# A change to a kernel

A Trainium2 kernel in raw Bass. Each change is traced through the code before it is run; then its result is given, and at the end why.

## The kernel

This version passes the check below. Parts that the changes do not touch are left out, as marked.

~~~python
from contextlib import ExitStack
import concourse.bass as bass
from concourse import mybir
ALU = mybir.AluOpType
ACT = mybir.ActivationFunctionType
AX = mybir.AxisListType
F32 = mybir.dt.float32
F32R = mybir.dt.float32r
U32 = mybir.dt.uint32
P = 128
BLK = 512
TPB = BLK // P
EPS = 1e-5
def build_kernel(nc, d, out):
    S, D = d["L0_attn_h_t"].shape[1:]
    NT = S // P
    NB = S // BLK
    C = d["L0_attn_W_DQ"].shape[1]
    H = d["L0_attn_W_QR"].shape[1] // C
    DK = d["L0_attn_W_UQ"].shape[1] // H
    C1 = C + 1
    KW = 2 * C
    SCALE = float(DK + C) ** -0.5
    assert D == P and DK == P and NT == 16 and H == 8 and C == 32
    ctx = ExitStack()
    with ctx:
        def sb(name, shape, dt=F32):
            return ctx.enter_context(nc.sbuf_tensor(name, shape, dt))
        def sem(name):
            return ctx.enter_context(nc.semaphore(name))
        ps = ctx.enter_context(nc.psum_tensor("ps", [P, 8, BLK], F32))
        X = sb("X", [P, NT, D])
        ident = sb("ident", [P, P])
        ones_row = sb("ones_row", [1, P])
        mhalf = sb("mhalf", [P, TPB])
        E = d["L0_ffn_gate_w"].shape[0]
        BN = d["L0_ffn_down_w"].shape[1]
        A = d["L1_attn_W_anchor"].shape[0]
        H1 = d["L1_attn_W_out"].shape[1] // A
        HP = H1 // 2
        M1 = d["L1_ffn_w_g"].shape[2]
        CH = E * M1 // P
        assert E == 8 and 2 * BN == P and 2 * A == P and E * M1 == CH * P
        gate0 = sb("gate0", [E, D])
        down0 = sb("down0", [P, E, D])
        down0_b = sb("down0_b", [P, E])
        up0 = sb("up0", [P, E, BN])
        up0_b = sb("up0_b", [E, D])
# ... lines 49 to 58 stand in the diff
        vare = sb("vare", [P, 2, TPB])
        ua = sb("ua", [P, NT, H * C])
        ld_l0, ld_l1a, ld_l1f = sem("ld_l0"), sem("ld_l1a"), sem("ld_l1f")
        attn = ctx.enter_context(ExitStack())
        def sb(name, shape, dt=F32, stack=attn):
            return stack.enter_context(nc.sbuf_tensor(name, shape, dt))
# ... lines 65 to 67 left out
        key1 = sb("key1", [P, S], F32R)
        key2 = sb("key2", [P, S], F32R)
        cq = sb("cq", [P, S], F32R)
# ... lines 71 to 76 left out
        def sb(name, shape, dt=F32, stack=folding):
            return stack.enter_context(nc.sbuf_tensor(name, shape, dt))
# ... lines 79 to 94 left out
        hn = sb("hn", [P, NT, D])
        hT = sb("hT", [P, NB, BLK])
# ... lines 97 to 102 left out
        s_const = sem("s_const")
# ... lines 104 to 107 left out
        s_g_ps, s_g, s_gb = sem("s_g_ps"), sem("s_g"), sem("s_gb")
# ... lines 109 to 111 left out
        s_khi, s_chi, s_klo, s_clo, s_k2 = sem("s_khi"), sem("s_chi"), sem("s_klo"), sem("s_clo"), sem("s_k2")
        s_sq_ps, s_sqe, s_sqd = sem("s_sq_ps"), sem("s_sqe"), sem("s_sqd")
        HD = H * DK
        with nc.Block() as block:
            @block.sync
            def _(sp):
                x_v = d["L0_attn_h_t"].rearrange("a (t p) d -> p (a t) d", p=P)
                for b in range(NB):
                    sp.dma_start(X[:, b * TPB:(b + 1) * TPB, :], x_v[:, b * TPB:(b + 1) * TPB, :]).then_inc(ld_x[b], 16)
                sp.wait_ge(ld_p, 16 * 7)
                sp.wait_ge(ld_w, 16 * 10)
                for r in (0, BN):
                    sp.dma_start(down0[r:r + BN, :, :], d["L0_ffn_down_w"].rearrange("e c d -> c e d")).then_inc(ld_l0, 16)
                    with nc.allow_non_contiguous_dma("8 x 64 words"):
                        sp.dma_start(down0_b[r:r + BN, :], d["L0_ffn_down_b"].rearrange("e c -> c e")).then_inc(ld_l0, 16)
                sp.dma_start(gate0[:, :], d["L0_ffn_gate_w"]).then_inc(ld_l0, 16)
                sp.dma_start(up0[:, :, :], d["L0_ffn_up_w"].rearrange("e d c -> d e c")).then_inc(ld_l0, 16)
                sp.dma_start(up0_b[:, :], d["L0_ffn_up_b"]).then_inc(ld_l0, 16)
# ... lines 130 to 136 stand in the diff
            def _(act):
                def load(dst, src, signal):
                    act.dma_start(dst, src).then_inc(signal, 16)
                def row(name):
                    return d[name].rearrange("(a n) -> a n", a=1)
                def col(name):
                    return d[name].rearrange("(n a) -> n a", a=1)
                for n, name in enumerate(("DKV", "KR", "DQ")):
                    load(w_kc[:, n * C:(n + 1) * C], d[f"L0_attn_W_{name}"], ld_p)
                    load(b_kc[n * C:(n + 1) * C, :], col(f"L0_attn_b_{name}"), ld_p)
                load(b_v[:, :], row("L0_attn_b_DKV").to_broadcast([P, C]), ld_p)
# ... lines 148 to 154 left out
                def keys(b):
                    cols = slice(b * BLK, (b + 1) * BLK)
                    act.wait_ge(s_proj, b + 1)
                    act.activation(key1[0:KW, cols], ps[0:KW, 4 + b % 2, :], ACT.Identity, bias=b_kc[0:KW, :]).then_inc(s_khi, 1)
                    act.activation(cq[KW:KW + C, cols], ps[KW:KW + C, 4 + b % 2, :], ACT.Identity,
                                   bias=b_kc[KW:KW + C, :]).then_inc(s_chi, 1)
# ... lines 161 to 166 left out
                for j, t in enumerate((uqT, ukT, uvT)):
                    act.wait_ge(s_wT_ps, j + 1)
                    act.copy(t[:, :, :], ps[:, j, 0:H * C1].rearrange("p (h c) -> p h c", h=H)).then_inc(s_wT, 1)
# ... lines 170 to 172 left out
                for r, n in ((0, C1), (64, C)):
                    for c0 in (0, 64):
                        act.copy(wa[r:r + n, 0:H, c0:c0 + C], a_ps[0:n, :, 0:C]).then_inc(s_a, 1)
                    act.copy(va[r:r + n, 0:H], a_ps[0:n, :, C:C1].rearrange("p h c -> p (h c)")).then_inc(s_a, 1)
                act.wait_ge(s_wa, 4)
                act.wait_ge(s_a, 6)
                act.copy(va_hi[:, :], va[:, :]).then_inc(s_wah, 1)
                act.copy(wa_hi[:, :, :], wa[:, :, :]).then_inc(s_wah, 1)
                keys(3)
                act.wait_ge(s_g_ps, 1)
                act.copy(g_w[:, :, :], ps[:, 0, 0:2 * D].rearrange("p (m n) -> p m n", m=2)).then_inc(s_g, 1)
# ... lines 184 to 189 stand in the diff
                def step(ins):
                    ins.then_inc(s_const, 1)
                    done[0] += 1
                    pool.wait_ge(s_const, done[0])
                def rstd_of(b):
# ... lines 195 to 197 left out
                    pool.tensor_scalar(vare[:, b % 2, :], mv[:, b % 2, :, 1], EPS, None, ALU.add).then_inc(s_ve, 1)
# ... lines 199 to 222 left out
            def _(dve):
# ... lines 224 to 245 left out
                def keys_lo(b):
                    cols = slice(b * BLK, (b + 1) * BLK)
# ... lines 248 to 281 left out
            def _(pe):
# ... lines 283 to 318 left out
                last.then_inc(s_g_ps, 1)
                for h in range(H):
                    last = pe.matmul(ps[0:1, 1, 0:D], uvT[:, h, C:C1], w_o[:, h, :], start=(h == 0), stop=(h == H - 1))
                last.then_inc(s_g_ps, 1)
                pe.wait_ge(s_wal, 1)
                for b in range(NB):
                    pe.wait_ge(s_clo, b + 1)
                    if b < 2:
                        pe.wait_ge(s_klo, b + 3)
                        pe.wait_ge(s_clo, b + 3)
                    else:
                        pe.wait_ge(s_sqe, b - 1)
# ... lines 331 to 336 stand in the diff
        p32 = sb("p32", [P, 2, 2 * BLK])
        p_hi = sb("p_hi", [P, 4, 2 * BLK], F32R)
        p_lo = sb("p_lo", [P, 4, 2 * BLK], F32R)
        mx = sb("mx", [P, 2, TPB, 2])
        nmx = sb("nmx", [P, 2, TPB], F32R)
        ident_r = sb("ident_r", [P, P], F32R)
        u_sb = sb("u_sb", [2 * C + 1, BLK])
        rden = sb("rden", [P, TPB])
        PAIRS = NT // 2
# ... lines 346 to 352 stand in the diff
        s_sc, s_exp, s_phi, s_pv = sem("s_sc"), sem("s_exp"), sem("s_phi"), sem("s_pv")
        s_plo, s_plo_pool = sem("s_plo"), sem("s_plo_pool")
        s_usb, s_utps, s_rden, s_ut = sem("s_usb"), sem("s_utps"), sem("s_rden"), sem("s_ut")
        sc_ps = [ps[:, 0:2, :], ps[:, 2:4, :]]
        def chunk_of(h, k, slot):
# ... lines 358 to 365 left out
        with nc.Block() as block:
            @block.gpsimd
            def _(pool):
                def weights(h):
                    for part, w in enumerate((wa_hi, wa_lo)):
                        pool.tensor_copy(w_head[:, part, :], w[:, bass.ds(h, 1), :].rearrange("p a c -> p (a c)")).then_inc(s_wh, 1)
                def low(g, b4):
                    pool.wait_ge(s_phi, g + 1)
                    pool.tensor_tensor(p_lo[:, b4, :], p32[:, b4 % 2, :], p_hi[:, b4, :].bitcast(F32),
                                       ALU.subtract).then_inc(s_plo_pool, 1)
                def head(h):
                    for k in range(NB):
                        for p in ON_POOL:
                            low(PAIRS * (4 * h + k) + p, p % 4)
                        if k == 1:
# ... lines 381 to 386 stand in the diff
            @block.tensor
            def _(pe):
                def query(n, k, head):
                    bank = 7 - k % 2
                    pe.wait_ge(s_wh, 2 * (head + 1))
                    cols = cq[:, k * BLK:(k + 1) * BLK]
                    pe.matmul(ps[:, bank, :], w_head[:, 0, :], cols, start=True, stop=False)
                    pe.matmul(ps[:, bank, :], w_head[:, 1, :], cols, start=False, stop=True).then_inc(s_qps, 1)
                def rows(n, k, c, first=False):
# ... lines 396 to 399 left out
                    i, half = c // 2, c % 2
# ... lines 401 to 405 left out
                def shift(n, k):
                    bank = 6 + k % 2
# ... lines 408 to 438 left out
                def head(h, h0):
                    for k in range(NB):
                        n = 4 * h + k
                        for slot in range(PAIRS):
# ... lines 443 to 452 left out
                            for j in range(2):
                                cols = slice((2 * slot + j) * P, (2 * slot + j + 1) * P)
# ... lines 455 to 485 left out
            def _(act):
# ... lines 487 to 500 left out
                def head(h, h0):
                    for k in range(NB):
                        n = 4 * h + k
                        for slot in range(PAIRS):
# ... lines 505 to 523 left out
                            act.activation(p32[:, slot % 2, :], sc_ps[slot % 2].rearrange("p a n -> p (a n)"), ACT.Exp,
                                           scale=SCALE).then_inc(s_exp, 1)
# ... lines 526 to 540 left out
            def _(dve):
# ... lines 542 to 576 left out
                dve.tensor_copy(ident_r[:, :], ident[:, :]).then_inc(s_idr, 1)
# ... lines 578 to 589 left out
                normalise(NBLK - 1, 3, H - 1)
        attn.close()
        def sb(name, shape, dt=F32):
            return ctx.enter_context(nc.sbuf_tensor(name, shape, dt))
# ... lines 594 to 600 stand in the diff
        w_hi = [sb(f"w_hi{n}", [P, E * M1], F32R) for n in range(3)]
        w_lo = [sb(f"w_lo{n}", [P, E * M1], F32R) for n in range(3)]
        gate1_hi = sb("gate1_hi", [P, E], F32R)
        gate1_lo = sb("gate1_lo", [P, E], F32R)
# ... lines 605 to 616 stand in the diff
            s = {n: sem(f"s_{tag}_{n}") for n in names}
            def on_vector_stats(dve, b):
                wait_x(dve, b)
                for i in range(TPB):
                    dve.bn_stats(stats[:, b % 2, i, :], X[:, TPB * b + i, :]).then_inc(s["st"], 1)
# ... lines 622 to 624 left out
            def on_gpsimd(pool, b):
                pool.wait_ge(s["mv"], TPB * (b + 1))
                if b >= 2:
                    pool.wait_ge(s["hn"], TPB * (b - 1))
                pool.tensor_scalar(vare[:, b % 2, :], mv[:, b % 2, :, 1], EPS, None, ALU.add).then_inc(s["ve"], 1)
                pool.wait_ge(s["ve"], b + 1)
                pool.tensor_tensor(rstd[:, b % 2, :], vare[:, b % 2, :], mhalf[:, :], ALU.pow).then_inc(s["rstd"], 1)
            def on_vector(dve, b):
                dve.wait_ge(s["rstd"], b + 1)
                for i in range(TPB):
                    t = TPB * b + i
                    dve.tensor_scalar(hn[:, t, :], X[:, t, :], mv[:, b % 2, i, 0:1], rstd[:, b % 2, i:i + 1],
                                      ALU.subtract, ALU.mult).then_inc(s["hn"], 1)
            def on_tensor(pe, b, bank):
                pe.wait_ge(s["hn"], TPB * (b + 1))
                for i in range(TPB):
                    last = pe.transpose(ps[:, bank, i * P:(i + 1) * P], hn[:, TPB * b + i, :], ident[:, :])
# ... lines 642 to 668 stand in the diff
            def _(sp):
                for n, name in enumerate(("w_g", "w_u")):
                    sp.dma_start(w_raw[n][:, :].rearrange("p (e m) -> p e m", e=E),
                                 d[f"L1_ffn_{name}"].rearrange("e d m -> d e m")).then_inc(ld_l1f, 16)
                sp.dma_start(w_raw[2][:, :].rearrange("p (c n) -> p c n", c=CH),
                             d["L1_ffn_w_d"].rearrange("e m d -> (e m) d").rearrange("(c p) d -> p c d", p=P)).then_inc(ld_l1f, 16)
# ... lines 675 to 771 stand in the diff
        g1 = sb("g1", [1, 8])
        coef = sb("coef", [P, 4, E])
        pick = sb("pick", [P, E])
        gb = sb("gb", [E, P])
        tmp_d = sb("tmp_d", [P, D, E])
        tmp_u = sb("tmp_u", [P, 2, BN, E])
        tmp_b = sb("tmp_b", [P, E])
        sel_d = sb("sel_d", [P, D])
        sel_u = sb("sel_u", [P, P])
        sel_b = sb("sel_b", [P, 1])
# ... lines 782 to 788 stand in the diff
        LOGIT, EXPD, PROB, TOP, IDX, OH0, OH1, CW0, CW1, GW = range(10)
# ... lines 790 to 810 stand in the diff
                    if b < NB:
# ... lines 812 to 861 stand in the diff
            def _(dve):
                done = [0]
                def step(ins):
# ... lines 865 to 872 stand in the diff
                step(dve.max(g8[:, TOP, :], g8[:, PROB, :]))
                step(dve.max_index(gi[:, :], g8[:, TOP, :], g8[:, PROB, :]))
                step(dve.tensor_copy(g8[:, IDX, :], gi[:, :]))
                step(dve.tensor_scalar(g8[:, OH0, :], iota8[0:1, :], g8[:, IDX, 0:1], None, ALU.is_equal))
                step(dve.tensor_scalar(g8[:, OH1, :], iota8[0:1, :], g8[:, IDX, 1:2], None, ALU.is_equal))
                step(dve.tensor_scalar(g1[:, 3:4], g8[:, TOP, 0:1], g8[:, TOP, 1:2], 1e-8, ALU.add, ALU.add))
                step(dve.reciprocal(g1[:, 4:5], g1[:, 3:4]))
                step(dve.tensor_scalar(g1[:, 5:7], g8[:, TOP, 0:2], g1[:, 4:5], None, ALU.mult))
                step(dve.tensor_scalar(g8[:, CW0, :], g8[:, OH0, :], g1[:, 5:6], None, ALU.mult))
                step(dve.tensor_scalar(g8[:, CW1, :], g8[:, OH1, :], g1[:, 6:7], None, ALU.mult))
                step(dve.tensor_tensor(g8[:, GW, :], g8[:, CW0, :], g8[:, CW1, :], ALU.add))
                dve.wait_ge(s_cfd, 3)
                dve.tensor_tensor(tmp_d[:, :, :], down0[:, :, :].rearrange("p e d -> p d e"),
# ... lines 886 to 900 stand in the diff
                    ln1_norm(dve, b)
                    if b >= 1:
                        ln1_lo(dve, b - 1, 4 + (b - 1) % 2)
                ln1_lo(dve, NB - 1, 4 + (NB - 1) % 2)
        early.close()
        late = ctx.enter_context(ExitStack())
        def sb(name, shape, dt=F32):
            return late.enter_context(nc.sbuf_tensor(name, shape, dt))
        pT = sb("pT", [P, HP, S])
        cen = emb[:, :, :].rearrange("p (b t) d -> p b (t d)", b=2).rearrange("p b (h a) -> p b h a", a=A)
        prb = ua[:, 0:NT // 2, :].rearrange("p (b t) d -> p b (t d)", b=2).rearrange("p b (h a) -> p b h a", a=A)
        nrm = sb("nrm", [P, 3, H1, A])
# ... lines 913 to 915 left out
        yT, zz = w_out, w_oT
        asum = sb("asum", [P, 4, HP])
        apart = sb("apart", [P, HP, NT])
        SCALE1 = float(A) ** -0.5
# ... lines 920 to 926 stand in the diff
            def _(pe):
                for t in range(NT + 2):
                    if t < NT:
                        if t >= 2:
                            pe.wait_ge(s_cen, t - 1)
                        for x, (h_part, w_part) in enumerate(((hT_hi, w_a_hi), (hT_hi, w_a_lo), (hT_lo, w_a_hi))):
# ... lines 933 to 936 left out
                    if t >= 2:
# ... lines 938 to 940 left out
                        for m in range(2):
                            if u >= 1:
                                pe.wait_ge(s_pT, HP * (u - 1) + 4 * (m + 1))
# ... lines 944 to 950 left out
                pe.wait_ge(s_yT, 2)
                for h in range(H1):
                    rows = slice((h % 2) * A, (h % 2 + 1) * A)
                    hp = h // 2
                    last = pe.matmul(ps[rows, hp // 4, (hp % 4) * P:(hp % 4 + 1) * P], yT[:, h * A:(h + 1) * A], w_v[:, h, :],
                                     start=True, stop=True)
                last.then_inc(s_z_ps, 1)
                pe.wait_ge(s_z, 2)
                for b in range(NB):
                    if b >= 2:
                        pe.wait_ge(s_x3, b - 1)
# ... lines 962 to 969 stand in the diff
                            pe.wait_ge(ln2["lo"], b - 2)
                        ln2_pe(pe, b - 1, 4 + (b - 1) % 2)
                pe.wait_ge(ln2["lo"], 2)
                ln2_pe(pe, 3, 5)
            @block.scalar
            def _(act):
                for t in range(NT + 2):
                    if t < NT:
# ... lines 978 to 980 left out
                        act.activation(prb[:, t % 2], cen[:, t % 2], ACT.Exp, scale=SCALE1).then_inc(s_pr, 1)
                    if t >= 2:
                        u = t - 2
                        for m in range(2):
                            act.wait_ge(s_pT_ps, 2 * u + m + 1)
                            for q in range(4):
                                act.activation(pT[:, 4 * m + q, u * P:(u + 1) * P], ps[:, 6 + m, q * P:(q + 1) * P],
                                               ACT.Copy, accum_out=apart[:, 4 * m + q, u:u + 1]).then_inc(s_pT, 1)
                act.wait_ge(s_y_ps, NT)
                for m in range(2):
                    act.copy(yT[:, m * BLK:(m + 1) * BLK], ps[:, 4 + m, :]).then_inc(s_yT, 1)
                for b in range(NB):
# ... lines 993 to 998 stand in the diff
                        pool.wait_ge(s_y_ps, t - 2)
                    pool.tensor_tensor(nrm[:, t % 3, :, :], prb[:, t % 2],
                                       trec[:, t % 2, :].unsqueeze(2).to_broadcast([P, H1, A]), ALU.mult).then_inc(s_nr, 1)
                for b in range(NB):
                    ln2_pool(pool, b)
            @block.vector
            def _(dve):
                for t in range(NT + 1):
                    if t < NT:
                        sc = ps[:, 2 * (t % 2):2 * (t % 2) + 2, :].rearrange("p m (h a) -> p (m h) a", a=A)
                        dve.wait_ge(s_ls, t + 1)
                        dve.tensor_reduce(tmax[:, t % 2, :], sc, AX.X, ALU.max).then_inc(s_tm, 1)
# ... lines 1011 to 1013 left out
                        dve.tensor_tensor(cen[:, t % 2], sc, tmax[:, t % 2, :].unsqueeze(2).to_broadcast([P, H1, A]),
                                          ALU.subtract).then_inc(s_cen, 1)
# ... lines 1016 to 1023 left out
                dve.wait_ge(s_pT, HP * NT)
                dve.tensor_reduce(asum[:, 0, :], apart[:, :, :], AX.X, ALU.add).then_inc(s_as, 1)
                dve.wait_ge(s_as, 1)
                dve.reciprocal(asum[:, 1, :], asum[:, 0, :]).then_inc(s_as, 1)
                dve.wait_ge(s_as, 2)
                dve.tensor_scalar(asum[:, 2, :], asum[:, 1, :], FMAX, None, ALU.is_le).then_inc(s_as, 1)
                dve.wait_ge(s_as, 3)
                dve.scalar_tensor_tensor(out=asum[:, 3, :], in0=asum[:, 1, :], scalar=FMAX, in1=asum[:, 2, :],
                                         op0=ALU.min, op1=ALU.mult).then_inc(s_as, 1)
                dve.wait_ge(s_as, 4)
                dve.wait_ge(s_z_ps, 1)
                for m in range(2):
                    dve.tensor_tensor(zz[:, 4 * m:4 * (m + 1), :], ps[:, m, :].rearrange("p (h n) -> p h n", h=4),
# ... lines 1037 to 1042 stand in the diff
                    ln2_norm(dve, b)
                    if b >= 1:
                        ln2_lo(dve, b - 1, 4 + (b - 1) % 2)
                ln2_lo(dve, NB - 1, 5)
        late.close()
        def sb(name, shape, dt=F32):
            return ctx.enter_context(nc.sbuf_tensor(name, shape, dt))
        sc1 = sb("sc1", [P, NT, E])
        top1 = sb("top1", [P, NT, E])
        idx1 = sb("idx1", [P, NT, E], U32)
        idf1 = sb("idf1", [P, NT, E])
        pd = sb("pd", [P, 4, NT])
# ... lines 1055 to 1073 left out
        with nc.Block() as block:
# ... lines 1075 to 1094 left out
            def _(pe):
# ... lines 1096 to 1105 left out
                for t in range(NT):
                    cols = slice(t * P, (t + 1) * P)
# ... lines 1108 to 1112 left out
                for n in range(NS + DLAG):
                    if n < NS:
                        b, c = n // CH, n % CH
                        cols, part = slice(b * BLK, (b + 1) * BLK), slice(c * P, (c + 1) * P)
# ... lines 1117 to 1153 left out
            def _(act):
# ... lines 1155 to 1166 left out
                for b in range(NB):
                    cols = slice(b * BLK, (b + 1) * BLK)
# ... lines 1169 to 1186 left out
            def _(dve):
                done = [0]
                def step(ins):
                    ins.then_inc(s_d1, 1)
                    done[0] += 1
                    dve.wait_ge(s_d1, done[0])
# ... lines 1193 to 1210 left out
                for b in range(NB):
                    cols = slice(b * BLK, (b + 1) * BLK)
                    dve.wait_ge(s_gt, 2 * (b + 1))
                    dve.tensor_tensor(gT[32:32 + E, cols], gTf[:, cols], gT[0:E, cols].bitcast(F32), ALU.subtract).then_inc(s_gtl, 1)
                for n in range(NS):
# ... lines 1216 to 1225 left out
                    if n % CH == 8 and n > CH or n == NS - 1:
                        o = n // CH if n == NS - 1 else n // CH - 1
                        dve.wait_ge(s_yt_ps, o + 1)
                        xb = X[:, TPB * o:TPB * (o + 1), :]
# ... lines 1230 to 1262 left out
~~~

## The check

Each version is built for the chip and then run in the instruction-level simulator with its race detector on. The run must end, and the outputs must be finite and agree with the reference within bounds. A version can fail by a data race, a semaphore race, a deadlock, NaN or inf, wrong values, a read of memory that it has not written, or a refusal by the build. The simulator fills memory that was never written with NaN and refuses most reads of bytes that still belong to an earlier tile.

## Change 1, to the kernel above

~~~diff
--- before.py
+++ after.py
@@ -49,10 +49,11 @@
         emb = sb("emb", [P, 2 * HP, D])
         anchor = sb("anchor", [A, A])
         w_out = sb("w_out", [P, H1 * A])
-        b_out = sb("b_out", [1, D])
+        b_out = sb("b_out", [P, D])
         gate1 = sb("gate1", [P, E])
         g_w = sb("g_w", [P, 2, D])
         g_b = sb("g_b", [1, D])
+        g_bias = sb("g_bias", [P, D])
         stats = sb("stats", [P, 2, TPB, 6])
         mv = sb("mv", [P, 2, TPB, 2])
         rstd = sb("rstd", [P, 2, TPB])
@@ -130,7 +131,7 @@
                 sp.dma_start(emb[:, :, :], d["L1_attn_W_emb"].rearrange("(t p) d -> p t d", p=P)).then_inc(ld_l1a, 16)
                 sp.dma_start(anchor[:, :], d["L1_attn_W_anchor"]).then_inc(ld_l1a, 16)
                 sp.dma_start(w_out[:, :], d["L1_attn_W_out"]).then_inc(ld_l1a, 16)
-                sp.dma_start(b_out[:, :], d["L1_attn_b_out"].rearrange("(a n) -> a n", a=1)).then_inc(ld_l1a, 16)
+                sp.dma_start(b_out[:, :], d["L1_attn_b_out"].rearrange("(a n) -> a n", a=1).to_broadcast([P, D])).then_inc(ld_l1a, 16)
                 sp.wait_ge(s_sqe, NB)
                 sp.dma_start(sq_dram.ap().rearrange("(h s) -> h s", h=H + 1), sq[:, :]).then_inc(s_sqd, 16)
             @block.scalar
@@ -184,6 +185,8 @@
                 for b in range(NB):
                     act.wait_ge(s_sq_ps, b + 1)
                     act.copy(sq[:, b * BLK:(b + 1) * BLK], ps[0:H + 1, 4 + b % 2, :]).then_inc(s_sqe, 1)
+                act.wait_ge(s_g_ps, 3)
+                act.copy(g_bias[:, :], ps[:, 2, 0:D]).then_inc(s_g, 1)
             @block.gpsimd
             def _(pool):
                 done = [0]
@@ -331,6 +334,9 @@
                     pe.matmul(ps[0:H + 1, 4 + b % 2, :], va_hi[:, :], cq[:, b * BLK:(b + 1) * BLK], start=True, stop=False)
                     pe.matmul(ps[0:H + 1, 4 + b % 2, :], va_lo[:, :], cq[:, b * BLK:(b + 1) * BLK], start=False,
                               stop=True).then_inc(s_sq_ps, 1)
+                pe.wait_ge(s_gb, 1)
+                pe.wait_ge(s_const, 5)
+                pe.matmul(ps[:, 2, 0:D], ones_row[:, :], g_b[:, :], start=True, stop=True).then_inc(s_g_ps, 1)
         folding.close()
         def sb(name, shape, dt=F32):
             return attn.enter_context(nc.sbuf_tensor(name, shape, dt))
@@ -346,7 +352,7 @@
         LAG = 3
         NBLK = H * NB
         ON_POOL = (0, 4)
-        s_idr = sem("s_idr")
+        s_idr, s_xb0 = sem("s_idr"), sem("s_xb0")
         s_wh = sem("s_wh")
         s_qps, s_qhi, s_qlo, s_qc = sem("s_qps"), sem("s_qhi"), sem("s_qlo"), sem("s_qc")
         s_mps, s_mrd, s_nmx, s_shps, s_shift = sem("s_mps"), sem("s_mrd"), sem("s_nmx"), sem("s_shps"), sem("s_shift")
@@ -381,6 +387,12 @@
                             pool.wait_ge(s_qps, 4 * h + 4)
                             weights(h + 1)
                 weights(0)
+                for b in range(NB):
+                    if b >= 1:
+                        pool.wait_ge(s_xb0, b)
+                    xb = X[:, TPB * b:TPB * (b + 1), :]
+                    pool.tensor_tensor(xb, xb, g_bias[:, :].unsqueeze(1).to_broadcast([P, TPB, D]), ALU.add).then_inc(s_xb0, 1)
+                pool.wait_ge(s_xb0, NB)
                 head(0)
                 with pool.Fori(1, H) as h:
                     head(h)
@@ -594,7 +606,6 @@
         hn = sb("hn_rows", [P, NT, D])
         hT_hi = sb("hT_hi", [P, S], F32R)
         hT_lo = sb("hT_lo", [P, S], F32R)
-        uaT = sb("uaT", [P, 2, BLK])
         anchors2 = sb("anchors2", [P, P])
         w_a_hi = sb("w_a_hi", [P, H1 * A], F32R)
         w_a_lo = sb("w_a_lo", [P, H1 * A], F32R)
@@ -605,12 +616,13 @@
         w_oT = sb("w_oT", [P, HP, D])
         w_v = sb("w_v", [P, H1, D])
         gate0T = sb("gate0T", [P, E])
-        mean_col = sb("mean_col", [P, 1])
+        hsum = sb("hsum", [P, NB])
         iota8 = sb("iota8", [P, E])
         early = ctx.enter_context(ExitStack())
         def sb(name, shape, dt=F32):
             return early.enter_context(nc.sbuf_tensor(name, shape, dt))
         hT = sb("hT_whole", [P, S])
+        uaT = sb("uaT", [P, 2, 2, BLK])
         w_raw = [sb(f"w_raw{n}", [P, E * M1]) for n in range(3)]
         def layernorm(tag, wait_x, whole):
             names = ("st", "mv", "ve", "rstd", "hn", "ps", "hT", "lo")
@@ -642,27 +654,29 @@
                 last.then_inc(s["ps"], 1)
             def on_scalar(act, b, bank):
                 act.wait_ge(s["ps"], b + 1)
-                act.copy((hT if whole else hT_hi)[:, b * BLK:(b + 1) * BLK], ps[:, bank, :]).then_inc(s["hT"], 1)
+                cols = slice(b * BLK, (b + 1) * BLK)
+                if whole:
+                    act.activation(hT[:, cols], ps[:, bank, :], ACT.Copy, accum_out=hsum[:, b:b + 1]).then_inc(s["hT"], 1)
+                else:
+                    act.copy(hT_hi[:, cols], ps[:, bank, :]).then_inc(s["hT"], 1)
             def on_vector_lo(dve, b, bank):
                 cols = slice(b * BLK, (b + 1) * BLK)
                 dve.wait_ge(s["hT"], b + 1)
                 dve.tensor_tensor(hT_lo[:, cols], ps[:, bank, :], hT_hi[:, cols].bitcast(F32), ALU.subtract).then_inc(s["lo"], 1)
             return s, on_vector_stats, on_gpsimd, on_vector, on_tensor, on_scalar, on_vector_lo
         s_uaT_ps, s_uaT, s_o_ps, s_x1 = sem("s_uaT_ps"), sem("s_uaT"), sem("s_o_ps"), sem("s_x1")
-        s_c2, s_an_ps, s_an, s_wa_ps, s_wa2 = sem("s_c2"), sem("s_an_ps"), sem("s_an"), sem("s_wa_ps"), sem("s_wa2")
-        s_wv_ps, s_wv, s_g0_ps, s_g0 = sem("s_wv_ps"), sem("s_wv"), sem("s_g0_ps"), sem("s_g0")
+        s_c2, s_an_ps, s_an, s_wo_ps, s_wo = sem("s_c2"), sem("s_an_ps"), sem("s_an"), sem("s_wo_ps"), sem("s_wo")
+        s_wa_ps, s_wa2, s_wa_lo, s_wv_ps, s_wv = sem("s_wa_ps"), sem("s_wa2"), sem("s_wa_lo"), sem("s_wv_ps"), sem("s_wv")
         ln0, ln0_stats, ln0_pool, ln0_norm, ln0_pe, ln0_act, _ = layernorm("ln0", lambda dve, b: dve.wait_ge(s_x1, b + 1), True)
-        s_wsp, s_wa_lo = sem("s_wsp"), sem("s_wa_lo")
+        s_wsp, s_wd = sem("s_wsp"), sem("s_wd")
         with nc.Block() as block:
             @block.gpsimd
             def _(pool):
                 pool.memset(anchors2[:, :], 0.0).then_inc(s_c2, 1)
                 pool.wait_ge(s_c2, 1)
-                pool.memset(mean_col[:, :], 1.0 / S).then_inc(s_c2, 1)
-                pool.wait_ge(s_c2, 2)
                 pool.iota(iota8[:, :], [[1, E]], base=0, channel_multiplier=0,
                           allow_small_or_imprecise_dtypes=True).then_inc(s_c2, 1)
-                pool.wait_ge(s_c2, 3)
+                pool.wait_ge(s_c2, 2)
                 for b in range(NB):
                     ln0_pool(pool, b)
             @block.sync
@@ -675,97 +689,75 @@
                 sp.dma_start(gate1[:, :], d["L1_ffn_w_gate"]).then_inc(ld_l1f, 16)
             @block.tensor
             def _(pe):
-                def out_block(b):
-                    if b >= 1:
-                        pe.wait_ge(s_uaT, 2 * b)
+                def turn_sums(b):
+                    if b >= 2:
+                        pe.wait_ge(s_uaT, 2 * (b - 1))
                     for m in range(2):
                         for i in range(TPB):
-                            last = pe.transpose(ps[:, m, i * P:(i + 1) * P], ua[:, TPB * b + i, m * P:(m + 1) * P], ident[:, :])
+                            last = pe.transpose(ps[:, 4 * (b % 2) + m, i * P:(i + 1) * P],
+                                                ua[:, TPB * b + i, m * P:(m + 1) * P], ident[:, :])
                         last.then_inc(s_uaT_ps, 1)
+                def output(b):
                     pe.wait_ge(s_uaT, 2 * (b + 1))
-                    if b >= 1:
-                        pe.wait_ge(s_x1, b)
+                    if b >= 2:
+                        pe.wait_ge(s_x1, b - 1)
                     for i in range(TPB):
-                        o = ps[:, 2, i * P:(i + 1) * P]
                         for m in range(2):
-                            pe.matmul(o, uaT[:, m, i * P:(i + 1) * P], g_w[:, m, :], start=(m == 0), stop=False)
-                        last = pe.matmul(o, ones_row[:, :], g_b[:, :], start=False, stop=True)
+                            last = pe.matmul(ps[:, 2 + b % 2, i * P:(i + 1) * P], uaT[:, b % 2, m, i * P:(i + 1) * P],
+                                             g_w[:, m, :], start=(m == 0), stop=(m == 1))
                     last.then_inc(s_o_ps, 1)
-                out_block(0)
-                out_block(1)
+                def norm_T(b):
+                    if b >= 2:
+                        pe.wait_ge(ln0["hT"], b - 1)
+                    ln0_pe(pe, b, 6 + b % 2)
+                turn_sums(0)
+                turn_sums(1)
+                output(0)
+                turn_sums(2)
+                output(1)
+                turn_sums(3)
+                norm_T(0)
+                output(2)
+                norm_T(1)
+                output(3)
                 pe.wait_ge(ld_l1a, 16 * 4)
                 pe.wait_ge(ld_l0, 16 * 7)
-                pe.transpose(ps[0:A, 4, 0:A], anchor[:, :], ident[0:A, 0:A])
-                pe.transpose(ps[:, 4, P:P + E], gate0[:, :], ident[0:E, 0:E]).then_inc(s_an_ps, 1)
+                pe.wait_ge(s_uaT, 8)
+                pe.transpose(ps[0:A, 0, 0:A], anchor[:, :], ident[0:A, 0:A])
+                pe.transpose(ps[:, 0, P:P + E], gate0[:, :], ident[0:E, 0:E]).then_inc(s_an_ps, 1)
+                norm_T(2)
                 for hp in range(HP):
-                    last = pe.transpose(ps[:, 5 + hp // 4, (hp % 4) * P:(hp % 4 + 1) * P], w_out[:, hp * P:(hp + 1) * P], ident[:, :])
-                last.then_inc(s_an_ps, 1)
-                out_block(2)
-                ln0_pe(pe, 0, 3)
-                out_block(3)
-                pe.wait_ge(s_an, 5)
-                for half in range(2):
-                    for q in range(4):
-                        hp = 4 * half + q
-                        last = pe.matmul(ps[:, 4 + half, q * P:(q + 1) * P], emb[:, hp, :], anchors2[:, :], start=True, stop=True)
-                    last.then_inc(s_wa_ps, 1)
-                pe.wait_ge(ln0["hT"], 1)
-                ln0_pe(pe, 1, 3)
-                for r in range(4):
-                    bank = (6, 7, 4, 5)[r]
-                    if r >= 2:
-                        pe.wait_ge(s_wa_lo, r - 1)
-                    for q in range(4):
-                        h = 8 * (r // 2) + 2 * q + r % 2
-                        rows = slice((h % 2) * A, (h % 2 + 1) * A)
-                        last = pe.matmul(ps[:, bank, q * P:(q + 1) * P], emb[rows, HP + h // 2, :], w_oT[rows, h // 2, :],
-                                         start=True, stop=True)
-                    last.then_inc(s_wv_ps, 1)
-                for b in (2, 3):
-                    pe.wait_ge(ln0["hT"], b)
-                    ln0_pe(pe, b, 3)
+                    last = pe.transpose(ps[:, 4 + hp // 4, (hp % 4) * P:(hp % 4 + 1) * P], w_out[:, hp * P:(hp + 1) * P], ident[:, :])
+                last.then_inc(s_wo_ps, 1)
+                norm_T(3)
             @block.scalar
             def _(act):
-                def out_block(b):
+                for b in range(NB):
                     for m in range(2):
                         act.wait_ge(s_uaT_ps, 2 * b + m + 1)
-                        if b >= 1:
-                            act.wait_ge(s_o_ps, b)
-                        act.copy(uaT[:, m, :], ps[:, m, :]).then_inc(s_uaT, 1)
-                out_block(0)
-                out_block(1)
+                        if b >= 2:
+                            act.wait_ge(s_o_ps, b - 1)
+                        act.copy(uaT[:, b % 2, m, :], ps[:, 4 * (b % 2) + m, :]).then_inc(s_uaT, 1)
+                ln0_act(act, 0, 6)
+                ln0_act(act, 1, 7)
                 act.wait_ge(s_an_ps, 1)
                 act.wait_ge(s_c2, 1)
-                act.copy(anchors2[0:A, 0:A], ps[0:A, 4, 0:A]).then_inc(s_an, 1)
-                act.copy(anchors2[A:P, A:P], ps[0:A, 4, 0:A]).then_inc(s_an, 1)
-                act.copy(gate0T[:, :], ps[:, 4, P:P + E]).then_inc(s_an, 1)
-                act.wait_ge(s_an_ps, 2)
+                act.copy(anchors2[0:A, 0:A], ps[0:A, 0, 0:A]).then_inc(s_an, 1)
+                act.copy(anchors2[A:P, A:P], ps[0:A, 0, 0:A]).then_inc(s_an, 1)
+                act.activation(gate0T[:, :], ps[:, 0, P:P + E], ACT.Copy, scale=1.0 / S).then_inc(s_an, 1)
+                ln0_act(act, 2, 6)
+                act.wait_ge(s_wo_ps, 1)
                 for m in range(2):
-                    act.copy(w_oT[:, 4 * m:4 * (m + 1), :], ps[:, 5 + m, :].rearrange("p (h n) -> p h n", h=4)).then_inc(s_an, 1)
-                out_block(2)
-                ln0_act(act, 0, 3)
-                out_block(3)
-                for m in range(2):
-                    act.wait_ge(s_wa_ps, m + 1)
-                    act.copy(w_a_hi[:, m * BLK:(m + 1) * BLK], ps[:, 4 + m, :]).then_inc(s_wa2, 1)
-                ln0_act(act, 1, 3)
-                for r in range(4):
-                    act.wait_ge(s_wv_ps, r + 1)
-                    act.copy(w_v[:, bass.ds(8 * (r // 2) + r % 2, 4, step=2), :], ps[:, (6, 7, 4, 5)[r], :].rearrange("p (h n) -> p h n", h=4)).then_inc(s_wv, 1)
-                ln0_act(act, 2, 3)
-                ln0_act(act, 3, 3)
+                    act.copy(w_oT[:, 4 * m:4 * (m + 1), :], ps[:, 4 + m, :].rearrange("p (h n) -> p h n", h=4)).then_inc(s_wo, 1)
+                ln0_act(act, 3, 7)
             @block.vector
             def _(dve):
                 for b in range(NB):
                     dve.wait_ge(s_o_ps, b + 1)
                     xb = X[:, TPB * b:TPB * (b + 1), :]
-                    dve.tensor_tensor(xb, ps[:, 2, :].rearrange("p (i n) -> p i n", i=TPB), xb, ALU.add).then_inc(s_x1, 1)
+                    dve.tensor_tensor(xb, ps[:, 2 + b % 2, :].rearrange("p (i n) -> p i n", i=TPB), xb, ALU.add).then_inc(s_x1, 1)
                     ln0_stats(dve, b)
                     ln0_norm(dve, b)
-                for m in range(2):
-                    cols = slice(m * BLK, (m + 1) * BLK)
-                    dve.wait_ge(s_wa2, m + 1)
-                    dve.tensor_tensor(w_a_lo[:, cols], ps[:, 4 + m, :], w_a_hi[:, cols].bitcast(F32), ALU.subtract).then_inc(s_wa_lo, 1)
         pooled = sb("pooled", [P, 1])
         g8 = sb("g8", [1, 12, E])
         gi = sb("gi", [1, E], U32)
@@ -782,7 +774,10 @@
         sel_dT = sb("sel_dT", [P, P])
         sel_uT = sb("sel_uT", [P, D])
         hid0 = sb("hid0", [P, 2, BLK])
-        s_pool_ps, s_pooled, s_lg, s_gv, s_ge = sem("s_pool_ps"), sem("s_pooled"), sem("s_lg"), sem("s_gv"), sem("s_ge")
+        bias0 = sb("bias0", [P, D])
+        warm = sb("warm", [1, 1])
+        s_pooled, s_lg, s_gv, s_ge = sem("s_pooled"), sem("s_lg"), sem("s_gv"), sem("s_ge")
+        s_b0_ps, s_b0, s_xb = sem("s_b0_ps"), sem("s_b0"), sem("s_xb")
         s_cf_ps, s_cfd, s_sel, s_selT_ps, s_selT = sem("s_cf_ps"), sem("s_cfd"), sem("s_sel"), sem("s_selT_ps"), sem("s_selT")
         s_h0_ps, s_h0, s_y0_ps, s_x2 = sem("s_h0_ps"), sem("s_h0"), sem("s_y0_ps"), sem("s_x2")
         ln1, ln1_stats, ln1_pool, ln1_norm, ln1_pe, ln1_act, ln1_lo = layernorm("ln1", lambda dve, b: dve.wait_ge(s_x2, b + 1), False)
@@ -790,21 +785,33 @@
         with nc.Block() as block:
             @block.tensor
             def _(pe):
-                for t in range(NT):
-                    last = pe.matmul(ps[:, 0, 0:1], hn[:, t, :], mean_col[:, :], start=(t == 0), stop=(t == NT - 1))
-                last.then_inc(s_pool_ps, 1)
                 pe.wait_ge(s_pooled, 1)
-                pe.matmul(ps[0:1, 1, 0:E], pooled[:, :], gate0T[:, :], start=True, stop=True).then_inc(s_lg, 1)
+                pe.matmul(ps[0:1, 7, 0:E], pooled[:, :], gate0T[:, :], start=True, stop=True).then_inc(s_lg, 1)
+                for r in range(4):
+                    for q in range(4):
+                        h = 8 * (r // 2) + 2 * q + r % 2
+                        rows = slice((h % 2) * A, (h % 2 + 1) * A)
+                        last = pe.matmul(ps[:, r, q * P:(q + 1) * P], emb[rows, HP + h // 2, :], w_oT[rows, h // 2, :],
+                                         start=True, stop=True)
+                    last.then_inc(s_wv_ps, 1)
+                for half in range(2):
+                    for q in range(4):
+                        hp = 4 * half + q
+                        last = pe.matmul(ps[:, 4 + half, q * P:(q + 1) * P], emb[:, hp, :], anchors2[:, :], start=True, stop=True)
+                    last.then_inc(s_wa_ps, 1)
                 pe.wait_ge(s_gv, 14)
-                pe.matmul(ps[:, 2, 0:4 * E], ones_row[:, :], g8[:, OH0:OH0 + 4, :].rearrange("p a e -> p (a e)"), start=True, stop=True).then_inc(s_cf_ps, 1)
-                pe.matmul(ps[0:E, 3, 0:P], g8[:, GW, :], ones_row[:, :], start=True, stop=True).then_inc(s_cf_ps, 1)
+                pe.matmul(ps[:, 7, 64:64 + 4 * E], ones_row[:, :], g8[:, OH0:OH0 + 4, :].rearrange("p a e -> p (a e)"), start=True, stop=True).then_inc(s_cf_ps, 1)
+                pe.matmul(ps[0:E, 7, P:2 * P], g8[:, GW, :], ones_row[:, :], start=True, stop=True).then_inc(s_cf_ps, 1)
+                pe.wait_ge(s_cfd, 4)
+                pe.matmul(ps[:, 7, 2 * P:2 * P + D], gb[:, :], up0_b[:, :], start=True, stop=True).then_inc(s_b0_ps, 1)
                 pe.wait_ge(s_sel, 2)
-                pe.transpose(ps[:, 4, 0:P], sel_d[:, :], ident[:, :]).then_inc(s_selT_ps, 1)
-                pe.wait_ge(s_sel, 4)
-                pe.transpose(ps[:, 5, 0:P], sel_u[:, :], ident[:, :]).then_inc(s_selT_ps, 1)
-                pe.wait_ge(s_selT, 2)
+                pe.transpose(ps[:, 6, 0:P], sel_d[:, :], ident[:, :]).then_inc(s_selT_ps, 1)
+                pe.wait_ge(s_selT, 1)
+                pe.wait_ge(s_wv, 4)
                 def ln1_block(b):
-                    if b >= 2:
+                    if b < 2:
+                        pe.wait_ge(s_wa_lo, b + 1)
+                    else:
                         pe.wait_ge(ln1["lo"], b - 1)
                     ln1_pe(pe, b, 4 + b % 2)
                 for b in range(NB + 1):
@@ -812,50 +819,69 @@
                         if b >= 2:
                             pe.wait_ge(s_h0, b - 1)
                         pe.matmul(ps[:, b % 2, :], sel_dT[:, :], hT[:, b * BLK:(b + 1) * BLK], start=True, stop=True).then_inc(s_h0_ps, 1)
+                    if b == 1:
+                        pe.wait_ge(s_sel, 6)
+                        pe.wait_ge(s_b0, 1)
+                        pe.transpose(ps[:, 7, 0:P], sel_u[:, :], ident[:, :]).then_inc(s_selT_ps, 1)
+                        pe.wait_ge(s_selT, 2)
                     if b >= 1:
                         pe.wait_ge(s_h0, b)
                         if b >= 2:
                             pe.wait_ge(s_x2, b - 1)
                         for i in range(TPB):
-                            o = ps[:, 6, i * P:(i + 1) * P]
-                            pe.matmul(o, hid0[:, (b - 1) % 2, i * P:(i + 1) * P], sel_uT[:, :], start=True, stop=False)
-                            last = pe.matmul(o, gb[:, :], up0_b[:, :], start=False, stop=True)
+                            last = pe.matmul(ps[:, 6, i * P:(i + 1) * P], hid0[:, (b - 1) % 2, i * P:(i + 1) * P], sel_uT[:, :],
+                                             start=True, stop=True)
                         last.then_inc(s_y0_ps, 1)
                     if b >= 2:
                         ln1_block(b - 2)
                 ln1_block(NB - 1)
             @block.scalar
             def _(act):
-                act.wait_ge(s_pool_ps, 1)
-                act.copy(pooled[:, :], ps[:, 0, 0:1]).then_inc(s_pooled, 1)
                 act.wait_ge(s_gv, 1)
-                act.activation(g8[:, EXPD, :], ps[0:1, 1, 0:E], ACT.Exp, bias=g1[:, 0:1], accum_out=g1[:, 1:2]).then_inc(s_ge, 1)
-                act.wait_ge(s_cf_ps, 1)
-                act.copy(coef[:, :, :], ps[:, 2, 0:4 * E].rearrange("p (a e) -> p a e", a=4)).then_inc(s_cfd, 1)
-                act.copy(pick[0:BN, :], ps[0:BN, 2, 0:E]).then_inc(s_cfd, 1)
-                act.copy(pick[BN:P, :], ps[BN:P, 2, E:2 * E]).then_inc(s_cfd, 1)
+                act.activation(g8[:, EXPD, :], ps[0:1, 7, 0:E], ACT.Exp, bias=g1[:, 0:1], accum_out=g1[:, 1:2]).then_inc(s_ge, 1)
+                act.wait_ge(s_ge, 1)
+                act.activation(warm[:, :], g1[:, 1:2], ACT.Gelu).then_inc(s_ge, 1)
+                for r in range(4):
+                    act.wait_ge(s_wv_ps, r + 1)
+                    act.copy(w_v[:, bass.ds(8 * (r // 2) + r % 2, 4, step=2), :], ps[:, r, :].rearrange("p (h n) -> p h n", h=4)).then_inc(s_wv, 1)
                 act.wait_ge(s_cf_ps, 2)
-                act.copy(gb[:, :], ps[0:E, 3, 0:P]).then_inc(s_cfd, 1)
+                act.copy(coef[:, :, :], ps[:, 7, 64:64 + 4 * E].rearrange("p (a e) -> p a e", a=4)).then_inc(s_cfd, 1)
+                act.copy(pick[0:BN, :], ps[0:BN, 7, 64:64 + E]).then_inc(s_cfd, 1)
+                act.copy(pick[BN:P, :], ps[BN:P, 7, 64 + E:64 + 2 * E]).then_inc(s_cfd, 1)
+                act.copy(gb[:, :], ps[0:E, 7, P:2 * P]).then_inc(s_cfd, 1)
+                for m in range(2):
+                    act.wait_ge(s_wa_ps, m + 1)
+                    act.copy(w_a_hi[:, m * BLK:(m + 1) * BLK], ps[:, 4 + m, :]).then_inc(s_wa2, 1)
+                act.wait_ge(s_b0_ps, 1)
+                act.copy(bias0[:, :], ps[:, 7, 2 * P:2 * P + D]).then_inc(s_b0, 1)
                 act.wait_ge(s_selT_ps, 1)
-                act.copy(sel_dT[:, :], ps[:, 4, 0:P]).then_inc(s_selT, 1)
-                act.wait_ge(s_selT_ps, 2)
-                act.copy(sel_uT[:, :], ps[:, 5, 0:P]).then_inc(s_selT, 1)
-                act.wait_ge(s_sel, 6)
+                act.copy(sel_dT[:, :], ps[:, 6, 0:P]).then_inc(s_selT, 1)
+                act.wait_ge(ld_l1f, 16 * 4)
+                act.copy(w_hi[2][:, :], w_raw[2][:, :]).then_inc(s_wd, 1)
+                act.wait_ge(s_sel, 4)
                 for b in range(NB):
                     act.wait_ge(s_h0_ps, b + 1)
                     if b >= 2:
                         act.wait_ge(s_y0_ps, b - 1)
                     act.activation(hid0[:, b % 2, :], ps[:, b % 2, :], ACT.Gelu, bias=sel_b[:, :]).then_inc(s_h0, 1)
+                    if b == 0:
+                        act.wait_ge(s_selT_ps, 2)
+                        act.copy(sel_uT[:, :], ps[:, 7, 0:P]).then_inc(s_selT, 1)
                 for b in range(NB):
                     ln1_act(act, b, 4 + b % 2)
             @block.gpsimd
             def _(pool):
                 pool.wait_ge(ld_l1f, 16 * 4)
-                for n, (hi, lo, raw) in enumerate(((gate1_hi, gate1_lo, gate1), *zip(w_hi, w_lo, w_raw))):
+                for n, (hi, lo, raw) in enumerate(((gate1_hi, gate1_lo, gate1), *zip(w_hi[:2], w_lo[:2], w_raw[:2]))):
                     pool.tensor_copy(hi[:, :], raw[:, :]).then_inc(s_wsp, 1)
                     pool.wait_ge(s_wsp, 2 * n + 1)
                     pool.tensor_tensor(lo[:, :], raw[:, :], hi[:, :].bitcast(F32), ALU.subtract).then_inc(s_wsp, 1)
                     pool.wait_ge(s_wsp, 2 * n + 2)
+                pool.wait_ge(s_b0, 1)
+                for b in range(NB):
+                    xb = X[:, TPB * b:TPB * (b + 1), :]
+                    pool.tensor_tensor(xb, xb, bias0[:, :].unsqueeze(1).to_broadcast([P, TPB, D]), ALU.add).then_inc(s_xb, 1)
+                    pool.wait_ge(s_xb, b + 1)
                 for b in range(NB):
                     ln1_pool(pool, b)
             @block.vector
@@ -865,8 +891,9 @@
                     ins.then_inc(s_gv, 1)
                     done[0] += 1
                     dve.wait_ge(s_gv, done[0])
+                dve.tensor_reduce(pooled[:, :], hsum[:, :], AX.X, ALU.add).then_inc(s_pooled, 1)
                 dve.wait_ge(s_lg, 1)
-                step(dve.tensor_reduce(g1[:, 0:1], ps[0:1, 1, 0:E], AX.X, ALU.max, negate=True))
+                step(dve.tensor_reduce(g1[:, 0:1], ps[0:1, 7, 0:E], AX.X, ALU.max, negate=True))
                 dve.wait_ge(s_ge, 1)
                 step(dve.reciprocal(g1[:, 2:3], g1[:, 1:2]))
                 step(dve.tensor_scalar(g8[:, PROB, :], g8[:, EXPD, :], g1[:, 2:3], None, ALU.mult))
@@ -886,15 +913,22 @@
                                   pick[:, :].unsqueeze(1).to_broadcast([P, D, E]), ALU.mult).then_inc(s_sel, 1)
                 dve.wait_ge(s_sel, 1)
                 dve.tensor_reduce(sel_d[:, :], tmp_d[:, :, :], AX.X, ALU.add).then_inc(s_sel, 1)
+                dve.tensor_tensor(tmp_b[:, :], down0_b[:, :], pick[:, :], ALU.mult).then_inc(s_sel, 1)
+                dve.wait_ge(s_sel, 3)
+                dve.tensor_reduce(sel_b[:, :], tmp_b[:, :], AX.X, ALU.add).then_inc(s_sel, 1)
                 dve.tensor_tensor(tmp_u[:, :, :, :], up0[:, :, :].rearrange("p e c -> p c e").unsqueeze(1).to_broadcast([P, 2, BN, E]),
                                   coef[:, 2:4, :].unsqueeze(2).to_broadcast([P, 2, BN, E]), ALU.mult).then_inc(s_sel, 1)
-                dve.wait_ge(s_sel, 3)
+                dve.wait_ge(s_sel, 5)
                 dve.tensor_reduce(sel_u[:, :].rearrange("p (k c) -> p k c", k=2), tmp_u[:, :, :, :], AX.X, ALU.add).then_inc(s_sel, 1)
-                dve.tensor_tensor(tmp_b[:, :], down0_b[:, :], pick[:, :], ALU.mult).then_inc(s_sel, 1)
-                dve.wait_ge(s_sel, 5)
-                dve.tensor_reduce(sel_b[:, :], tmp_b[:, :], AX.X, ALU.add).then_inc(s_sel, 1)
+                dve.wait_ge(s_wd, 1)
+                dve.tensor_tensor(w_lo[2][:, :], w_raw[2][:, :], w_hi[2][:, :].bitcast(F32), ALU.subtract).then_inc(s_wd, 1)
+                for m in range(2):
+                    cols = slice(m * BLK, (m + 1) * BLK)
+                    dve.wait_ge(s_wa2, m + 1)
+                    dve.tensor_tensor(w_a_lo[:, cols], ps[:, 4 + m, :], w_a_hi[:, cols].bitcast(F32), ALU.subtract).then_inc(s_wa_lo, 1)
                 for b in range(NB):
                     dve.wait_ge(s_y0_ps, b + 1)
+                    dve.wait_ge(s_xb, b + 1)
                     xb = X[:, TPB * b:TPB * (b + 1), :]
                     dve.tensor_tensor(xb, ps[:, 6, :].rearrange("p (i n) -> p i n", i=TPB), xb, ALU.add).then_inc(s_x2, 1)
                     ln1_stats(dve, b)
@@ -920,7 +954,7 @@
         FMAX = 3.4028234663852886e38
         s_ls, s_tm, s_cen, s_pr = sem("s_ls"), sem("s_tm"), sem("s_cen"), sem("s_pr")
         s_ts, s_tr, s_nr, s_y_ps, s_pT_ps, s_pT = sem("s_ts"), sem("s_tr"), sem("s_nr"), sem("s_y_ps"), sem("s_pT_ps"), sem("s_pT")
-        s_yT, s_as, s_z_ps, s_z, s_o1_ps, s_x3, s_oc = sem("s_yT"), sem("s_as"), sem("s_z_ps"), sem("s_z"), sem("s_o1_ps"), sem("s_x3"), sem("s_oc")
+        s_yT, s_as, s_z_ps, s_z, s_o1_ps, s_x3 = sem("s_yT"), sem("s_as"), sem("s_z_ps"), sem("s_z"), sem("s_o1_ps"), sem("s_x3")
         ln2, ln2_stats, ln2_pool, ln2_norm, ln2_pe, ln2_act, ln2_lo = layernorm("ln2", lambda dve, b: dve.wait_ge(s_x3, b + 1), False)
         with nc.Block() as block:
             @block.tensor
@@ -962,8 +996,8 @@
                     for i in range(TPB):
                         o = ps[:, 2 + b % 2, i * P:(i + 1) * P]
                         for hp in range(HP):
-                            pe.matmul(o, pT[:, hp, b * BLK + i * P:b * BLK + (i + 1) * P], zz[:, hp, :], start=(hp == 0), stop=False)
-                        last = pe.matmul(o, ones_row[:, :], b_out[:, :], start=False, stop=True)
+                            last = pe.matmul(o, pT[:, hp, b * BLK + i * P:b * BLK + (i + 1) * P], zz[:, hp, :], start=(hp == 0),
+                                             stop=(hp == HP - 1))
                     last.then_inc(s_o1_ps, 1)
                     if b >= 1:
                         if b >= 3:
@@ -993,6 +1027,10 @@
                     ln2_act(act, b, 4 + b % 2)
             @block.gpsimd
             def _(pool):
+                for b in range(NB):
+                    xb = X[:, TPB * b:TPB * (b + 1), :]
+                    pool.tensor_tensor(xb, xb, b_out[:, :].unsqueeze(1).to_broadcast([P, TPB, D]), ALU.add).then_inc(s_xb, 1)
+                    pool.wait_ge(s_xb, NB + b + 1)
                 for t in range(NT):
                     pool.wait_ge(s_tr, t + 1)
                     if t >= 3:
@@ -1037,6 +1075,7 @@
                                       asum[:, 3, 4 * m:4 * (m + 1)].unsqueeze(2).to_broadcast([P, 4, D]), ALU.mult).then_inc(s_z, 1)
                 for b in range(NB):
                     dve.wait_ge(s_o1_ps, b + 1)
+                    dve.wait_ge(s_xb, NB + b + 1)
                     xb = X[:, TPB * b:TPB * (b + 1), :]
                     dve.tensor_tensor(xb, ps[:, 2 + b % 2, :].rearrange("p (i n) -> p i n", i=TPB), xb, ALU.add).then_inc(s_x3, 1)
                     ln2_stats(dve, b)
~~~

### Trace

**Step 1. Hunks in order.**
- `b_out` becomes [P, D]; `g_bias` [P, D] is new.
- The `b_out` DMA becomes a broadcast, still on `ld_l1a`.
- Folding block: PE writes `ps[:, 2, 0:D]` (`s_g_ps` 3) and ACT copies it to `g_bias` (`s_g`).
- Attention block: Pool adds `g_bias` into X, on `s_xb0`.
- `uaT` moves to `early` as [P, 2, 2, BLK]; `hsum` replaces `mean_col`.
- `on_scalar` gains `accum_out`.
- Block three gets new banks and order; the w_a and w_v products leave it.
- Block four (router) uses bank 7, adds `bias0`, `warm`, `s_wd`, `s_xb`, and reorders `s_sel`.
- Late block: Pool adds `b_out`; the bias matmul is gone; DVE waits on `s_xb`.

**Step 2. `g_bias`.** The matmul has K=1, M=128, N=128, so all 128 rows of bank 2 columns 0:128 are written. PE waits `s_gb` 1 and `s_const` 5. The writer of `g_b` and the constant steps are left out, so those two counts cannot be verified. Bank 2 held the third weight transpose, read by ACT under `s_wT_ps` 3. ACT reads it long before the `s_sq_ps` copies, and PE's last b=3 iteration waits `s_sqe` 2, which ACT raises after those reads. ACT's reads are therefore closed; other readers of bank 2 are unseen. `s_g_ps` is raised only by PE, whose matmuls complete in order, so thresholds 1, 2 and 3 are each met by one increment.

**Step 3. X in the attention block.** Pool does four adds; trip b≥1 waits `s_xb0` b, and a final wait takes 4. The slices are disjoint and the operands are SBUF fp32, legal on GpSimd. Does another engine touch X there? The printed lines of that block have no X. `weights(0)` is issued first, so PE's `s_wh` 2 is met. No cycle forms.

**Step 4. Block three, PE against ACT.**
- `turn_sums(0)` takes banks 0,1 and (1) takes 4,5. `output(0)` waits `s_uaT` 2 and uses bank 2. `turn_sums(2)` waits 2, after ACT read banks 0,1.
- `output(1)` waits 4, bank 3. `turn_sums(3)` waits 4, after ACT read 4,5.
- ACT at b=2 overwrites `uaT[:, 0]` after `s_o_ps` 1; at b=3 `uaT[:, 1]` after 2.
- `output(2)` waits `s_x1` 1 for bank 2; `output(3)` waits 2 for bank 3. DVE reads bank 2+b%2, matching.
- `norm_T(0)` needs `hn` 4, which DVE gives after `s_o_ps` 1 and Pool's rstd. DVE b=1 needs `s_o_ps` 2, issued before `norm_T(0)`. DVE b=2 needs `output(2)`, issued after `norm_T(0)`, whose inputs are ready. No cycle.

Each column group in `output` runs m=0 with start and m=1 with stop before the next group, so clearing a bank's bits harms no open group.

**Step 5. Tail of block three.** The anchor and gate transposes go to bank 0 after `s_uaT` 8, so ACT's b=2 reads are over. `w_out` transposes go to banks 4,5, last read by ACT at b=3, within the same 8. `norm_T(2)` waits `hT` 1 for bank 6; `norm_T(3)` waits 2 for bank 7. ACT's order is ln0(0), ln0(1), anchors, ln0(2), w_oT, ln0(3), the same as PE's. `anchors2` is copied after `s_c2` 1, the memset. The iota now waits 2−1=1, then Pool takes 2: two increments exist.

**Step 6. The mean.** `hsum[:, b]` sums 512 tokens per feature; DVE reduces four columns into `pooled`; `gate0T` is scaled by 1/S. The product equals the former mean times the gate. `accum_out` on a Copy already fills `apart` without clearing.

**Step 7. Bank 7 in the router block.** PE writes 0:8 and raises `s_lg`. DVE reads it (`s_gv` 1), then ACT (`s_ge` 1). Steps: reduce, reciprocal, PROB, max, max_index, IDX, OH0, OH1, add, reciprocal, g1, CW0, CW1, GW: 14. PE's `s_gv` 14 thus follows both reads. Columns 64:96 and 128:256 are written, and ACT waits `s_cf_ps` 2 before reading. The bias matmul at 256:384 waits `s_cfd` 4, after ACT's last such read. The `sel_u` transpose waits `s_b0` 1. No PE write overlaps a reader of the bank.

**Step 8. Could PE and ACT block each other?** ACT: exp, warm, w_v ×4, coefficients, w_a_hi, bias0, sel_dT, w_hi[2], `s_sel` 4, gelu 0, then `s_selT_ps` 2. PE: logits, w_v banks 0–3, w_a banks 4,5, cf, b0, sel_d transpose, `s_selT` 1, `s_wv` 4, h0(0), h0(1), `s_sel` 6, sel_u transpose, `s_selT` 2. DVE reaches `s_sel` 6 with only `s_cfd` 3. Everything ACT awaits is issued by PE earlier. `warm` reads `g1[:, 1:2]` after waiting `s_ge` 1.

**Step 9. DVE order.** `s_sel`: tmp_d 1, sel_d 2, tmp_b 3, sel_b 4, tmp_u 5, sel_u 6. ACT's bias read at 4 and PE's transposes at 2 and 6 match. `s_wd` 1 comes from ACT, 2 from DVE after it. `w_a_lo` waits `s_wa2`, and `ln1_block(0/1)` waits `s_wa_lo` 1/2 before overwriting banks 4/5. Bank 6 goes from sel_d to y0 after `s_selT` 1.

**Step 10. The layer-norm loop.** DVE at b=1 waits ACT's first `ln1_act`, which follows gelu(3). That needs h0(3) and `s_y0_ps` 2. PE at b=2 needs `s_x2` 1 and hn(0); at b=3 it issues h0(3) on `s_h0` 2. All are available; no cycle.

**Step 11. X adds.** Pool raises `s_xb` 1..4 after `s_b0` 1; DVE waits b+1 before touching slice b. In the late block Pool raises 5..8 and DVE waits NB+b+1. `b_out` is loaded on all 128 rows, and PE waited `ld_l1a` 64 in block three. Pool's weight splits now end at `s_wsp` 6; a later wait on 8 would be in omitted lines, and none is printed.

**Step 12. Space.** `uaT` leaves the persistent stack (−4096 B) and `g_bias` adds 512, so the late stage, with `pT` at 65536 B and `nrm` at 12288, shrinks. Early grows by 8192 + 512 + a word. Apart from weight-sized `w_raw`, early holds about 33 KB; `w_raw` at M1=256 adds 24 KB, below late's 78 KB. M1 is not printed, so the total is not exact.

**Step 13. Weighing.** No fault was found. The riskiest new access is the folding matmul into bank 2 reading `g_b`; it is guarded by `pe.wait_ge(s_gb, 1)` and `pe.wait_ge(s_const, 5)`, whose producers are omitted. In printed code the riskiest is bank 7, closed by the `s_gv` 14, `s_cfd` 4 and `s_b0` 1 waits. The version is expected to pass.

Verdict before the run: it passes the check (chance of passing: 84 in 100).

### Result

The version passed the check.

## Why change 1 passed

A near version failed with a data race:

~~~text
PsumBankConflict: PSUM bank conflict (core 0): Activation READ(ps) and the earlier PE WRITE(ps) both use PSUM bank 7, partitions 0-31, and nothing orders them: the earlier instruction is PE instruction #3118 and engine Activation is only synchronized with PE instructions through #3117.
Prior Instruction I-3407 :  PE Matmult out=[dt.float32@ps_set+3712:[[4096, 8], [1, 128]]] in=[dt.float32@ones_row_set:[[128, 1], [1, 128]], dt.float32@g8_set+72:[[96, 1], [1, 8]]] start_tensor_calc=True stop_tensor_calc=True tile_size=(32, 32) tile_position=(0, 0)  update:S[s_cf_ps]++1
[cut]
~~~

From that version to this one:

~~~diff
--- before.py
+++ after.py
@@ -845,9 +845,8 @@
                     act.wait_ge(s_wv_ps, r + 1)
                     act.copy(w_v[:, bass.ds(8 * (r // 2) + r % 2, 4, step=2), :], ps[:, r, :].rearrange("p (h n) -> p h n", h=4)).then_inc(s_wv, 1)
-                act.wait_ge(s_cf_ps, 1)
+                act.wait_ge(s_cf_ps, 2)
                 act.copy(coef[:, :, :], ps[:, 7, 64:64 + 4 * E].rearrange("p (a e) -> p a e", a=4)).then_inc(s_cfd, 1)
                 act.copy(pick[0:BN, :], ps[0:BN, 7, 64:64 + E]).then_inc(s_cfd, 1)
                 act.copy(pick[BN:P, :], ps[BN:P, 7, 64 + E:64 + 2 * E]).then_inc(s_cfd, 1)
-                act.wait_ge(s_cf_ps, 2)
                 act.copy(gb[:, :], ps[0:E, 7, P:2 * P]).then_inc(s_cfd, 1)
                 for m in range(2):
~~~

The place most open to failure is PSUM bank 7 in the router block. PE writes two products there back to back: `ps[:, 7, 64:64 + 4 * E]` and `ps[0:E, 7, P:2 * P]`. The columns are disjoint, but the bank and partitions 0-31 are shared.

ACT's copies into `coef` and `pick` now stand behind `act.wait_ge(s_cf_ps, 2)`, so both products have completed before ACT reads. The later bias product waits for `s_cfd` 4, after ACT's four copies, and the `sel_u` transpose waits for `s_b0` 1.

The near version waited only for `s_cf_ps` 1 before the `coef` copy. Its message shows the prior Matmult at `ps_set+3712`, which is 7·512+128: bank 7, column 128, eight output partitions, with `update:S[s_cf_ps]++1`. That is the GW product, #3118, while ACT was synchronized only through #3117. The reader is likely the `coef` copy, the first ACT read after that wait.

The deciding rule is in the message and in the Trainium skill's PSUM page: two engines must be ordered per bank and 32-partition quadrant, whatever the columns. That page reports wrong reads and error 1004 on trn2 for such collisions. This kernel's near version on a chip: not run.

The trace in hindsight. The forecast was right. Step 7 decided it, with "ACT waits `s_cf_ps` 2 before reading" and the 14 counted `s_gv` steps; step 13's list of guards for bank 7 leaves that wait out.

Step 8 is false in "Everything ACT awaits is issued by PE earlier": `s_gv` 1 and `s_sel` 4 come from DVE, and `ld_l1f` 64 from DMAs. Those producers do not depend on the ACT waits they serve, so no cycle follows.

Steps 2, 3, 11 and 12 rested on left-out lines or an assumed M1. For the simulator, the pass settles the `s_gb` and `s_const` guards, other uses of X, any later `s_wsp` wait, and space.

To carry over. When small PE products are packed into one PSUM bank, check that another engine's first read waits for the last PE write already issued to that bank and quadrant, not merely for the product whose columns it reads.
